# A change to a kernel

A Trainium2 kernel in Tile. Each change is traced through the code before it is run; then its result is given, and at the end why.

## The inputs

From the reference program:

~~~python
kernel_name = 'mk_conv_seq_d2_conv_nchw384_70bf76'
~~~

The reference program's inputs, by name, type and shape:

~~~text
x: float32 [8, 384, 32, 32]
L0_conv_w_qkv: float32 [1152, 384]
L0_conv_b_qkv: float32 [1152]
L0_conv_w_proj: float32 [384, 384]
L0_conv_b_proj: float32 [384]
L0_conv_g1: float32 [384]
L0_conv_beta1: float32 [384]
L0_conv_g2: float32 [384]
L0_conv_beta2: float32 [384]
L0_conv_w_fc1: float32 [1536, 384]
L0_conv_b_fc1: float32 [1536]
L0_conv_w_fc2: float32 [384, 1536]
L0_conv_b_fc2: float32 [384]
L1_conv_dw_w: float32 [384, 1, 7, 7]
L1_conv_dw_b: float32 [384]
L1_conv_ln_w: float32 [384]
L1_conv_ln_b: float32 [384]
L1_conv_w1: float32 [384, 1536]
L1_conv_b1: float32 [1536]
L1_conv_grn_gamma: float32 [1536]
L1_conv_grn_beta: float32 [1536]
L1_conv_w2: float32 [1536, 384]
L1_conv_b2: float32 [384]
~~~

## The kernel

This version passes the check below. Parts that the changes do not touch are left out, as marked.

~~~python
import heapq
from contextlib import ExitStack
import concourse.bass as bass
import concourse.tile as tile
from concourse import mybir
from concourse._compat import with_exitstack
from concourse.masks import make_identity
F32 = mybir.dt.float32
AF = mybir.ActivationFunctionType
ALU = mybir.AluOpType
AX = mybir.AxisListType
P = 128
B, C, H, W = 8, 384, 32, 32
N = H * W
CT = C // P
HEADS, HD = 8, 48
NP = HEADS // 2
HID = 4 * C
HT = HID // P
KS, PAD = 7, 3
HP, WP = H + 2 * PAD, W + 2 * PAD
NH = N // 2
KT = N // P
VW = HD + 1
# ... lines 25 to 30 stand in the diff
SUM_LOW, SUM_HIGH = 1e-25, 1e25
FORMS = (
    "-a11-a12+a31",
    "+a21+a22+a31+a32",
    "-a21-a22+a33",
    "a32",
    "+a21+a22+a31",
    "-a11-a12-a33",
    "+a11+a12",
    "+a22-a23-a33",
    "+a11+a12+a13-a23-a33",
    "+a12+a21+a31",
    "a33",
    "-a12+a23+a33",
    "-a12",
    "-a12+a13-a33",
    "-a23-a33",
# ... lines 48 to 53 left out
_WIDTHS = [
    ("bqk", 2 * CT), ("bv", NP), ("bproj", CT), ("g1", CT), ("beta1", CT), ("g2", CT), ("beta2", CT),
    ("bfc1", HT), ("bfc2", CT), ("dww", CT * KS * KS), ("dwb", CT), ("lnw", CT), ("lnb", CT),
    ("b1", HT), ("gamma", HT), ("gbeta", HT), ("b2", CT),
]
VEC, _n = {}, 0
for _name, _w in _WIDTHS:
    VEC[_name] = (_n, _w)
    _n += _w
NVEC = _n
class Flow:
    def __init__(self):
        self.now, self.n, self.due, self.inside = 0.0, 0, [], False
    def pe(self, us):
        self.now += us
        if self.inside:
            return
        self.inside = True
        while self.due and self.due[0][0] <= self.now:
            at, _, chain, paced = heapq.heappop(self.due)
            self._step(chain, at, paced)
        self.inside = False
    def _step(self, chain, at, paced):
        wait = next(chain, None)
        if wait is not None:
            self.n += 1
            heapq.heappush(self.due, ((at if paced else self.now) + wait, self.n, chain, paced))
    def spawn(self, chain, paced=False):
        self._step(chain, self.now, paced)
        return chain
    def finish(self, chain):
        if chain is None:
            return
        self.due = [d for d in self.due if d[2] is not chain]
        heapq.heapify(self.due)
        inside, self.inside = self.inside, True
        for _ in chain:
            pass
        self.inside = inside
@with_exitstack
def block_kernel(
# ... lines 95 to 101 left out
    wfc1: bass.AP,
# ... lines 103 to 106 left out
):
    nc = tc.nc
    PSUM = bass.MemoryType.PSUM
    const = ctx.enter_context(tc.tile_pool(name="const", bufs=1))
    one = ctx.enter_context(tc.tile_pool(name="one", bufs=1))
    two = ctx.enter_context(tc.tile_pool(name="two", bufs=2))
    three = ctx.enter_context(tc.tile_pool(name="three", bufs=3))
    ring = ctx.enter_context(tc.tile_pool(name="ring", bufs=9))
    small = ctx.enter_context(tc.tile_pool(name="small", bufs=4))
    dram = ctx.enter_context(tc.tile_pool(name="dram", bufs=4, space=bass.MemoryType.DRAM))
    ps_s = ctx.enter_context(tc.tile_pool(name="ps_s", bufs=2, space=PSUM))
    ps_o = ctx.enter_context(tc.tile_pool(name="ps_o", bufs=4, space=PSUM))
# ... lines 119 to 124 stand in the diff
    def half(h):
        return slice(h * NH, (h + 1) * NH)
    def image_of(t, b):
        return t[b] if isinstance(b, int) else t[bass.ds(b, 1)].rearrange("o c n -> (o c) n")
    def load_x(b, tag, parts=2, engine=nc.sync):
        xt = one.tile([P, CT, N], F32, tag=tag, name=f"{tag}_{b}")
        src = image_of(x, b).rearrange("(c p) n -> p c n", p=P)
        for i in range(parts):
            cols = slice(i * N // parts, (i + 1) * N // parts)
            engine.dma_start(out=xt[:, :, cols], in_=src[:, :, cols])
        return xt
# ... lines 136 to 144 left out
    pad = const.tile([P, CT, HP, WP], F32, name="pad")
    v = const.tile([P, KT, HEADS * VW + 64 - VW], F32, name="v")
    attn = const.tile([P, NP, NH], F32, name="attn")
# ... lines 148 to 152 left out
    bfc1 = const.tile([P, HT], F32, name="bfc1_f")
    b1 = const.tile([P, HT], F32, name="b1_f")
    b2 = const.tile([P, CT], F32, name="b2_f")
    def col(name, i):
        at, width = VEC[name]
        assert i < width
        return vec[:, at + i : at + i + 1]
    def inner(ct):
        return pad[:, ct, PAD : PAD + H, PAD : PAD + W]
    def image(ap):
        return ap.rearrange("p (h w) -> p h w", h=H)
    def o_tile(name):
        return ps_o.tile([P, NH], F32, tag="o", name=name)
    def weighted(dst, part, name, k):
        if k == 0:
            nc.vector.tensor_scalar(dst, part, col(name, 0), None, ALU.mult)
        else:
            nc.vector.scalar_tensor_tensor(dst, part, col(name, k), dst, ALU.mult, ALU.add)
    def column_sums(ps, i, weights, rows=slice(0, P)):
        nc.tensor.matmul(out=ps[rows, i : i + 1], lhsT=weights, rhs=ones[:, 0:1], start=True, stop=True)
        flow.pe(0.2)
    def columns(name):
        at, width = VEC[name]
        return vec[:, at : at + width]
    class Weights:
        def __init__(self, plan, held=None):
            self.todo = list(plan)
# ... lines 180 to 188 left out
        def load(self):
            if self.todo and self.todo[0][0][0] == self.held:
                self.owed += 1
            elif self.todo:
                key, source = self.todo.pop(0)
                t = ring.tile([P, 6 * P], F32, tag="w", name="_".join(str(k) for k in key))
                if source is not None:
                    nc.sync.dma_start(out=t[:, : source.shape[1]], in_=source)
                self.tiles[key] = t.rearrange("p (k o) -> p k o", o=P)
        def at(self, *key):
            return self.tiles[key]
        def used(self, *key):
            del self.tiles[key]
            self.load()
    def chunk(w, c):
        return w[:, c * 6 * P : (c + 1) * 6 * P]
# ... lines 205 to 210 stand in the diff
        at = ((m - 1) * HT + 4 * (k - 1)) * P
        return w[:, at : at + 4 * P]
    def plan_thirds(name, w, sums):
        plan = []
        for i, form in enumerate(FORMS):
            plain = form[0] == "a"
            plan.append(((name, i), block_of(w, int(form[1]), int(form[2])) if plain else sums[:, i, :]))
        return plan
    def plan_fc2_fast(tag):
        return plan_thirds(f"fc2_{tag}", wfc2, s_fc2)
    def plan_qk(tag):
        return [((f"qk_{tag}", m), s_qk[:, m, :]) for m in range(CT)]
    def plan_w1(tag, fast=True):
        plan = []
        for i in range(NC):
            plan.append(((f"w1_{tag}", i, "A"), chunk(w1, i)))
            if fast:
                plan.append(((f"w1_{tag}", i, "S"), s_w1[:, i, :, :].rearrange("p j o -> p (j o)")))
        return plan
    def plan_w2(tag, fast=True):
        if fast:
            return plan_thirds(f"w2_{tag}", w2, s_w2)
        return [((f"w2_{tag}", a), chunk(w2, c)) for c, a in enumerate(RAW)]
    def linear(lhsT, rhs, nk, name):
        ps = ps_s.tile([P, N], F32, tag="s", name=name)
        for k in range(nk):
            for h in range(2):
                nc.tensor.matmul(
                    out=ps[:, half(h)],
                    lhsT=lhsT(k),
                    rhs=rhs(k)[:, half(h)],
# ... lines 242 to 244 left out
            flow.pe(2 * U)
        return ps
    def linear_half(lhsT, rhs, nk, h, name):
        ps = o_tile(name)
# ... lines 249 to 261 left out
    def other_table(dst, src, function, **kw):
        nc.scalar.activation(dst, src, function, **kw)
        table[0] = None
    def token_sums(t, name, fold, wait):
# ... lines 266 to 271 left out
        rows = [slice(0, 64), slice(64, P)]
        parts = [(fold, slice(0, width))]
        if fold == "columns":
            parts = [(j, slice(j * width // 2, (j + 1) * width // 2)) for j in range(2)]
        for j, cols in parts:
# ... lines 277 to 279 left out
        for j, cols in parts:
# ... lines 281 to 286 left out
    def layernorm(src, dst, h, eps, g, name, switch, spare=None, spaced=False, slow=1.0, fold=None, wait=3.4, gentle=False):
        cols = h if isinstance(h, slice) else half(h)
# ... lines 289 to 301 left out
        totals = yield from token_sums(a, f"{name}_sum{h}", fold, wait)
        yield 0.8
        for ct in range(CT):
# ... lines 305 to 312 left out
        for ct in range(CT):
# ... lines 314 to 322 left out
        totals = yield from token_sums(squares[0], f"{name}_var{h}", fold, wait)
# ... lines 324 to 332 left out
        for ct in range(CT):
# ... lines 334 to 339 left out
        tiles = [three.tile([P, 2, NH], F32, tag="p", name=f"{name}_{i}") for i in range(2)]
        return [t[:, j, :] for t in tiles for j in range(2)]
    def abreast(*args, places=averages, fold=True, wait=3.4, gentle=False, factor=1.4):
# ... lines 343 to 347 left out
        while chains:
            waits = []
            for chain in list(chains):
                wait = next(chain, None)
                if wait is None:
                    chains.remove(chain)
                else:
                    waits.append(wait)
# ... lines 356 to 365 left out
    def qk(b, xn, weights=None):
        big = one.tile([P, HT * N], F32, tag="big", name=f"qk_{b}")
        parts = big[:, : 2 * NP * N].rearrange("p (i m n) -> p i m n", i=2, m=NP)
        moves = [(own, other) for i in range(2) for own, other in pieces(lambda m: parts[:, i, m, :])]
        def finish(i, m, src, cols=slice(0, N)):
            at = i * CT + m
            bias = bqk[:, at : at + 1]
            nc.scalar.activation(parts[:, i, m, cols], src, AF.Identity, bias=bias, scale=1.0 if i else SCALE)
# ... lines 374 to 387 left out
        def plain(i, m):
            finish(i, m, linear(*args(i, m), f"qk_{b}_{i * CT + m}"))
            move(i, m)
        def fast(m):
            b11, b12, b21, b22, b31, b32 = (xn[:, s, half(n)] for s in range(CT) for n in range(2))
            t1, t2, t3, t4 = (attn[:, i, :] for i in range(4))
            a11, a12, a13, _, a22, a23 = (wqk_sb[:, k, i * CT + m, :] for i in range(2) for k in range(CT))
            sums = weights.at(f"qk_{b}", m)
            s1, s2, s3, s4 = (sums[:, k, :] for k in range(4))
            c11, c12, c21, c22 = (parts[:, i, m, half(n)] for i in range(2) for n in range(2))
# ... lines 398 to 401 left out
            def product(*pairs):
                bank = o_tile(f"qk_{b}_{m}")
                accumulate(bank, list(pairs))
                return bank
            def plus(dst, bank, part):
# ... lines 407 to 438 left out
    def values(b, xn, tiles=range(KT)):
# ... lines 440 to 452 left out
        for ct in range(CT):
# ... lines 454 to 466 left out
    def average(b, qh, m, outs, sums, backs):
# ... lines 468 to 472 left out
        at = (qh * NP + m) * 8
        part = sums[:, at : at + 8]
        rows = attn[HD : HD + 65 : 64, m, :]
# ... lines 476 to 498 left out
    def attention(b, xt, qT, kT, last_tile, ready, first):
        sums = two.tile([P, 2 * NP * 8], F32, tag="sums", name=f"sums_{b}")
        outs, chains, ps, backs = {}, {}, {}, ({}, {})
# ... lines 502 to 517 left out
        def product(qh, m, t, p):
            if t == 0:
                for i in range(2):
                    outs[i] = o_tile(f"o_{b}_{qh}_{m}_{i}")
            for i in range(2):
                keys = slice(64 * i, 64 * i + 64)
                for j in range(2):
                    at = (2 * m + j) * VW
                    nc.tensor.matmul(
                        out=outs[i][64 * j : 64 * j + 64, :],
                        lhsT=v[keys, t, at : at + 64],
                        rhs=p[keys, j, :],
                        start=(t == 0),
                        stop=(t == KT - 1),
                    )
            flow.pe(U)
            if t == KT - 1:
                chains[qh, m] = flow.spawn(average(b, qh, m, dict(outs), sums, backs[qh]))
        steps = [(qh, m, t) for qh in range(2) for m in ORDER for t in range(KT)]
        ln_table()
        ln = None
        for n in range(len(steps) + 2):
# ... lines 540 to 549 left out
            if n - 2 == len(steps) // 2 + 6:
                for chain in first:
                    flow.finish(chain)
                xn = one.tile([P, CT, N], F32, tag="xn", name=f"xn2_{b}")
# ... lines 554 to 558 left out
                ln = layernorm(xt, xn, 0, eps0, "g2", f"ln2_{b}", False, spaced=True, slow=slow, fold="columns", wait=4.5)
                ln = flow.spawn(ln)
# ... lines 561 to 570 left out
    def exact_attention(xt, qT, kT):
        nc.vector.memset(attn, 0.0)
        for qt in range(N // P):
            for m in range(NP):
                for j in range(2):
                    q0 = qt * P
                    head = 2 * m + j
                    rows = slice(64 * j, 64 * j + HD)
# ... lines 579 to 586 left out
                    p = three.tile([P, N], F32, tag="p", name=f"xp_{tag}")
                    rsum = small.tile([P, 1], F32, tag="rsum", name=f"xrsum_{tag}")
                    nc.scalar.activation(p, s, AF.Exp, bias=nmax, accum_out=rsum)
                    nc.vector.reciprocal(rsum, rsum)
                    nc.vector.tensor_scalar(p, p, rsum, None, ALU.mult)
                    pT = three.tile([P, KT, P], F32, tag="p", name=f"xpT_{tag}")
                    for g in range(2):
# ... lines 594 to 597 left out
                        nc.scalar.copy(pT[:, 4 * g : 4 * g + 4, :], ps)
                    o = o_tile(f"xo_{tag}")
                    orow = slice(64 * j, 64 * j + HD)
# ... lines 601 to 608 left out
                    nc.vector.tensor_copy(attn[orow, m, q0 % NH : q0 % NH + P], o[orow, :P])
            if (qt + 1) * P % NH == 0:
                for own, other in pieces(lambda k: attn[:, k, :]):
                    nc.sync.dma_start(out=other, in_=own)
                proj("x", xt, qt * P // NH)
    def gelu_half(hid, m, h, xn, weights, wname, name):
        w = weights.at(wname, m // CM)[:, m % CM * CT : (m % CM + 1) * CT, :]
        ps = linear_half(lambda k: w[:, k, :], lambda k: xn[:, k, :], CT, h, f"{name}_{h}_{m}")
        other_table(hid[:, m, half(h)], ps, AF.Gelu, bias=bfc1[:, m : m + 1])
    def difference(dst, more, less):
        nc.scalar.mul(dst, less, -1.0)
        nc.gpsimd.dma_start(out=dst, in_=more, accum_op=ALU.add)
    def pad_half(xt, r, n):
        rows = slice(n * H // 2, (n + 1) * H // 2)
        nc.scalar.copy(inner(r)[:, rows, :], xt[:, r, half(n)].rearrange("p (h w) -> p h w", w=W))
# ... lines 624 to 633 stand in the diff
            if m == 3 and rest:
# ... lines 635 to 649 stand in the diff
        by_thirds(xt, hid, e, True, weights, f"fc2_{tag}", bias, lambda r, n: pad_half(xt, r, n), f"fc2_{b}")
    def by_thirds(xt, hid, e, made, weights, wname, column, done, name):
        b11, b12, b21, b22, b31, b32 = (
            [hid[:, 4 * k + 2 * i : 4 * k + 2 * i + 2, half(n)] for i in range(2)] for k in range(3) for n in range(2)
        )
        c11, c12, c21, c22, c31, c32 = (xt[:, r, half(n)] for r in range(CT) for n in range(2))
        spare = three.tile([P, 2, NH], F32, tag="p", name=f"{name}_spare")
        count = iter(range(len(FORMS)))
        def product(pairs):
            n = next(count)
            if n % 2:
                bank = ps_s.tile([P, 2, NH], F32, tag="s", name=f"{name}_p{n}")[:, 0, :]
            else:
                bank = o_tile(f"{name}_p{n}")
            w = weights.at(wname, n)
            accumulate(bank, [(w[:, k, :], pairs[k // 2][:, k % 2, :]) for k in range(4)])
            weights.used(wname, n)
            return bank
        def copy(dst, bank):
            nc.scalar.copy(dst, bank)
            return dst
        def temporary(key):
            return two.tile([P, NH], F32, tag="r", name=f"{name}_{key}")
        def bias(r, dst, part):
            nc.vector.scalar_tensor_tensor(dst, part, column(r), dst, ALU.add, ALU.add)
        def op(dst, x, y, which=ALU.add):
            nc.vector.tensor_tensor(dst, x, y, which)
        def both_pairs(dst, x, y, which=ALU.add):
            for i in range(2):
                op(dst[i], x[i], y[i], which)
                yield 1.6
        def adding(dst, src):
            for i in range(2):
                nc.gpsimd.dma_start(out=dst[i], in_=src[i], accum_op=ALU.add)
        making_e = None if made else flow.spawn(both_pairs(e, b11, b12, ALU.subtract), paced=True)
        n16 = copy(spare[:, 0, :], product(b12))
        bias(2, c31, product(b21))
# ... lines 687 to 698 left out
        n17 = copy(spare[:, 1, :], product(f))
# ... lines 700 to 729 left out
        op(c12, p, c12)
        op(c11, n18, c11)
        op(n17, n18, n17)
        op(c22, n17, c22)
        done(1, 1)
        bias(1, c21, n17)
        op(c12, product(b32), c12)
        done(0, 1)
        flow.finish(making_d)
        p = product(d)
        op(c11, p, c11)
        done(0, 0)
        op(c21, p, c21)
        done(1, 0)
    def mlp_by_halves(b, xt, xn, weights, ln, rest, between):
        hid = one.tile([P, HT * N], F32, tag="big", name=f"hid_{b}").rearrange("p (m n) -> p m n", m=HT)
        for h in range(2):
            wa, wb = f"fc1_{b}_{h}", f"fc2_{b}_{h}"
            flow.finish(ln)
            for m in range(HT):
                gelu_half(hid, m, h, xn, weights, wa, f"fc1_{b}")
                if m % CM == CM - 1:
                    weights.used(wa, m // CM)
                if m == 5 and h == 0:
                    rest()
                    ln = flow.spawn(layernorm(xt, xn, 1, eps0, "g2", f"ln2_{b}", True, slow=2.0))
                if m == HT - 1 and h == 0:
                    between(0, -1, ln)
            for ct in range(CT):
                keys = RAW[2 * ct : 2 * ct + 2]
                tiles = [weights.at(wb, key)[:, k, :] for key in keys for k in range(6)]
                ps = linear_half(lambda k: tiles[k], lambda k: hid[:, k, :], HT, h, f"fc2_{b}_{ct}_{h}")
                for key in keys:
                    weights.used(wb, key)
                add_first(xt, ct, h, ps)
                pad_half(xt, ct, h)
                between(h, ct)
    def keep(b, xt):
# ... lines 768 to 777 stand in the diff
                yield 1.0
# ... lines 779 to 800 stand in the diff
                        while quiet:
                            yield 1.0
                        yield 3.0
                    t = three.tile([P, NH], F32, tag="res", bufs=4, name=f"tap_{ct}_{i}_{h}")
                    y0 = dy + h * H // 2
                    window = pad[:, ct, y0 : y0 + H // 2, dx : dx + W]
                    tap = col("dww", ct * KS * KS + i)
                    nc.scalar.mul(t.rearrange("p (h w) -> p h w", w=W), window, tap)
                    nc.gpsimd.dma_start(out=acc[:, ct, half(h)], in_=t, accum_op=ALU.add)
                    yield us
            taken[ct] = flow.now + 8.0
        yield 8.0
        taken.clear()
    def block_differences(acc):
        b11, b12, b21, b22 = (acc[:, s, half(n)] for s in range(2) for n in range(2))
        t1, t2, t3, t4 = (attn[:, i, :] for i in range(4))
        yield 3.0
        for dst, one_, other in ((t1, b12, b11), (t2, b22, t1), (t3, b22, b12), (t4, b21, t2)):
            nc.vector.tensor_tensor(dst, one_, other, ALU.subtract)
            yield 1.2
    def grn_up(b, acc, weights, tag):
        y = one.tile([P, HT * N], F32, tag="big", name=f"y_{b}").rearrange("p (m n) -> p m n", m=HT)
        gx = small.tile([P, HT], F32, tag="gx", name=f"gx_{b}")
        b11, b12, b21, b22, b31, b32 = (acc[:, s, half(n)] for s in range(CT) for n in range(2))
        t1, t2, t3, t4 = (attn[:, i, :] for i in range(4))
        wa = f"w1_{tag}"
        spent = {}
        def finish(m):
            other_table(y[:, m, :], y[:, m, :], AF.Gelu, bias=b1[:, m : m + 1])
# ... lines 830 to 833 left out
        for i in range(HT // 2):
            j = i + HT // 2
            raw, sums = weights.at(wa, i, "A"), weights.at(wa, i, "S")
            a11, a12, a13, a22, a23 = (raw[:, k, :] for k in range(5))
            s1, s2, s3, s4 = (sums[:, k, :] for k in range(4))
            spent[i] = ps_s.tile([P, 2, NH], F32, tag="s", name=f"h_{b}_{i}_5")
            p5 = spent[i][:, 0, :]
            c11, c12, c21, c22 = (y[:, m, half(n)] for m in (i, j) for n in range(2))
            def product(*pairs):
                bank = o_tile(f"h_{b}_{i}")
                accumulate(bank, list(pairs))
                return bank
            def plus(dst, bank, part):
# ... lines 847 to 877 left out
    def grn_down_straight(b, y, kept, weights, tag, index, todo):
        rows = [r for r, _ in todo]
        res = []
# ... lines 881 to 883 left out
                t = three.tile([P, NH], F32, tag="res", bufs=4, name=f"res_{b}_{r}_{part.start}")[:, : part.stop - part.start]
                nc.sync.dma_start(out=t, in_=kept[r * P : (r + 1) * P, part])
                res.append(t)
        for _ in range(3):
# ... lines 888 to 904 left out
    LAST = [slice(i * W, j * W) for i, j in ((0, 13), (13, 22), (22, 32))]
    def places():
# ... lines 907 to 909 left out
        spans_a = [(flat(one.tile([P, CT, N], F32, tag="xn", name="y_xn")), 6), (flat(v), 6)]
# ... lines 911 to 914 left out
        def at(k, part):
            if part.start == 0:
                return a[k]
            return b[k][:, part.start - na : part.stop - na]
        return at
    def last_up(acc, y, n, gx, weights):
        part, wa = LAST[n], f"w1_{B - 1}_{n}"
# ... lines 922 to 933 left out
    def grn_scale(b, gx, weights, tag, y=None):
        other_table(gx, gx, AF.Sqrt)
        yield 6.5
        ps = o_tile(f"gxsum_{b}")
# ... lines 938 to 956 left out
    def scaled(b, w, key, spare=False):
# ... lines 958 to 977 left out
    def after(first, chain, us=0):
        if us:
            yield us
        while first is not None and first.gi_frame is not None:
            yield 1.0
        yield from chain
# ... lines 984 to 986 left out
    def folds(weights):
# ... lines 988 to 996 left out
        ps = o_tile("bv_f")
        for head in range(HEADS):
            j, m = head % 2, head // 2
            column_sums(ps, m, t[:, head * HD : (head + 1) * HD], slice(64 * j, 64 * j + HD))
        for j in range(2):
            rows = slice(64 * j, 64 * j + HD)
            nc.vector.tensor_tensor(bv[rows, :], ps[rows, :NP], columns("bv")[rows, :], ALU.add)
# ... lines 1004 to 1006 left out
        ps = o_tile("bfc1")
        for m in range(HT):
            column_sums(ps, m, u[:, m * P : (m + 1) * P])
        nc.vector.tensor_tensor(bfc1, ps[:, :HT], columns("bfc1"), ALU.add)
        ps = o_tile("bout")
        for ct in range(CT):
# ... lines 1013 to 1021 left out
    def prepare(weights, aside):
        def blocks(name):
            t = one.tile([P, CT, N], F32, tag="acc", name=name).rearrange("p c n -> p (c n)")
            return t.rearrange("p (j k o) -> p j k o", j=4, o=P)
        def sums(t):
            a11, a21, a22, a12 = (t[:, j] for j in range(4))
            nc.vector.tensor_tensor(a22, a21, a22, ALU.add)
            nc.vector.tensor_tensor(a21, a11, a21, ALU.subtract)
            nc.vector.tensor_tensor(a11, a22, a11, ALU.subtract)
            nc.vector.tensor_tensor(a12, a12, a11, ALU.subtract)
        order = ("S2", "S3", "S1", "S4")
        def load_blocks(w, name, *which):
            t = one.tile([P, CT, N], F32, tag="acc", name=name).rearrange("p c n -> p (c n)")
# ... lines 1035 to 1042 stand in the diff
            nc.vector.tensor_tensor(dst, x, y, ALU.subtract)
        def add(dst, x, y):
# ... lines 1045 to 1051 stand in the diff
            add(a23, a23, a33)
            add(a11, a11, a12)
            keep_form(6, a11)
            sub(a31, a31, a11)
            keep_form(0, a31)
            yield 2.0
            add(x, a11, a13)
            sub(x, x, a23)
            keep_form(8, x)
            nc.vector.scalar_tensor_tensor(y, a11, -1.0, a33, ALU.mult, ALU.subtract)
            keep_form(5, y)
            yield 2.0
            sub(z, a23, a12)
            keep_form(11, z)
            sub(a13, a13, a12)
            sub(a13, a13, a33)
            keep_form(13, a13)
            yield 2.0
            nc.vector.tensor_scalar(a12, a12, -1.0, None, ALU.mult)
# ... lines 1071 to 1080 stand in the diff
            add(a12, a12, a21)
            add(a12, a12, a31)
            keep_form(9, a12)
            yield 2.0
            add(a22, a21, a22)
            sub(a33, a33, a22)
            keep_form(2, a33)
            add(a22, a22, a31)
            keep_form(4, a22)
            add(a32, a32, a22)
            keep_form(1, a32)
        def shift_through_w1():
            for i in range(0, HT // 2, CT):
                t = one.tile([P, CT, N], F32, tag="xn", name=f"w1_lnb_{i}").rearrange("p c n -> p (c n)")
# ... lines 1095 to 1098 left out
                for r, order in enumerate(((0, 1, 2), (5, 3, 4))):
                    dst = t[:, :, order[0], :]
                    nc.vector.tensor_scalar(dst, dst, col("lnb", 0), None, ALU.mult)
                    for k in (1, 2):
                        nc.vector.scalar_tensor_tensor(dst, t[:, :, order[k], :], col("lnb", k), dst, ALU.mult, ALU.add)
                yield 5.0
                ps = ps_s.tile([P, N], F32, tag="s", name=f"b1_{i}")
                for r, a in enumerate((0, 5)):
# ... lines 1107 to 1110 left out
        def shift_through_w2():
            for r in range(CT):
# ... lines 1113 to 1117 left out
                for s in range(2):
                    g = columns("gbeta")[:, s * h : (s + 1) * h].unsqueeze(2).to_broadcast((P, h, P))
                    nc.vector.tensor_tensor(t[:, s], t[:, s], g, ALU.mult)
# ... lines 1121 to 1124 left out
                ps = ps_s.tile([P, N], F32, tag="s", name=f"b2_{r}")
                column_sums(ps, 0, t[:, 0, 0, :])
                nc.vector.tensor_tensor(b2[:, r : r + 1], ps[:, :1], col("b2", r), ALU.add)
        if aside:
            yield from shift_through_w1()
            return
        t = one.tile([P, CT, N], F32, tag="acc", name="qk_sums").rearrange("p c n -> p (c n)")
# ... lines 1132 to 1136 left out
        sub(t[:, 3], a12, t[:, 1])
        for j in range(4):
            nc.gpsimd.dma_start(out=s_qk[:, :, j * P : (j + 1) * P], in_=t[:, j])
        yield from forms("fc2", wfc2, s_fc2)
        weights.release()
        t = blocks("w1_sums")
        tiles = w1.rearrange("p (i a o) -> p i a o", a=6, o=P)
        for j, a in enumerate((0, 5, 3, 1)):
            nc.gpsimd.dma_start(out=t[:, j], in_=tiles[:, :, a, :])
        yield 22.0
        sums(t)
# ... lines 1148 to 1153 stand in the diff
        n = N // 4
        chains = [layernorm(xn, xn, slice(i * n, (i + 1) * n), eps0, "g1", "ln1_0", False) for i in range(4)]
        for step in range(2 * 3 + 9):
            for i, chain in enumerate(chains):
                if 0 <= step - 2 * i < 8:
                    next(chain, None)
            if step >= 8 and step % 2 == 0:
                i = (step - 8) // 2
                values(0, xn, range(2 * i, 2 * i + 2))
    def main():
        nc.gpsimd.memset(ones, 1.0)
# ... lines 1165 to 1168 left out
        xn = load_x(0, "xn", 4)
        nc.scalar.dma_start(out=vec, in_=vecs)
        load_wqkv(nc.scalar, nc.sync)
        nc.sync.dma_start(out=wproj_sb, in_=wproj.rearrange("p (c o) -> p c o", c=CT))
        ln_table()
        first_values(xn)
        nc.gpsimd.memset(bv, 0.0)
        nc.gpsimd.memset(pad, 0.0)
        nc.gpsimd.memset(low, 1.0)
        nc.gpsimd.memset(high, 1.0)
        make_identity(nc, ident)
        xt = load_x(0, "x", engine=nc.gpsimd)
# ... lines 1181 to 1187 stand in the diff
            plan += plan_w1(b - 1, b < B - 1)
            if b == B - 1:
                plan += plan_w1(f"{b}_0", False)
            plan += plan_w2(b - 1, b < B - 1)
            if b < B - 1:
                plan += plan_qk(b + 1)
        plan += plan_w1(f"{B - 1}_1", False) + plan_w1(f"{B - 1}_2", False)
        plan += plan_w2(f"{B - 2}_b", False)[4:] + plan_w2(B - 1, False)
        weights = Weights(plan, "fc2_0")
        t = three.tile([P, 2, NH], F32, tag="p", name="wqk_beta1").rearrange("p a n -> p (a n)")[:, : 2 * C]
        for k in range(CT):
            weighted(t, wqk_sb[:, k, :, :].rearrange("p m o -> p (m o)"), "beta1", k)
        ps = o_tile("bqk")
# ... lines 1201 to 1203 left out
        nc.vector.tensor_scalar(bqk[:, :CT], bqk[:, :CT], SCALE, None, ALU.mult)
        state = {"help": None, "xn": xn, "conv": None, "acc": None, "norm1": None, "norm3": None}
        kept = {}
        def start_conv(b, us, *first):
            acc = state["acc"] = one.tile([P, CT, N], F32, tag="acc", name=f"acc_{b}")
            taken = {}
            state["conv"] = flow.spawn(convolution(acc, us, first, taken=taken), paced=True)
            state["help"] = flow.spawn(help_convolution(acc, 2.7, taken), paced=True)
        def conv_norm(b, ln):
            if b > 0:
                acc = state["acc"]
                how = dict(wait=5.0) if b < B - 1 else dict(wait=3.4, factor=2.4)
                norm = abreast(acc, acc, eps1, "lnw", f"ln3_{b - 1}", True, **how)
                if b < B - 1:
                    norm = sequence(norm, block_differences(acc))
                state["norm3"] = flow.spawn(after(ln, after(state["help"], after(state["conv"], norm))))
        def next_norms(b):
# ... lines 1221 to 1223 left out
            if b + 1 < B:
# ... lines 1225 to 1236 left out
        def last_norm(part, slow):
            return layernorm(last, last, part, eps1, "lnw", f"ln3_{B - 1}", True, slow=slow)
        ready = [], []
        def last_convolution(h, ct, ln=None):
            if ct < 0:
                conv_norm(B - 1, ln)
                next_norms(B - 1)
                return
            ready[h].append(ct)
            if ct == 0:
                rows = (LAST[0].stop // W, H) if h else (0, LAST[0].stop // W)
                conv = convolution(last, 0.86 if h else 0.66, (), *rows, ready[h])
                state["conv"] = flow.spawn(after(state["conv"], conv), paced=True)
                if h == 0:
                    state["norm_a"] = flow.spawn(after(state["conv"], last_norm(LAST[0], 2.6)))
        for b in range(B):
            if b == 0:
                folding = flow.spawn(after(None, folds(weights), 8))
                preparing = flow.spawn(after(None, prepare(weights, False), 4))
                aside = flow.spawn(after(folding, prepare(weights, True), 4))
            q_and_k = qk(b, state["xn"], weights if b else None)
            ln2, rest, xn = attention(b, xt, *q_and_k, (folding, aside) if b == 0 else ())
            if b < B - 1:
                mlp(b, xt, xn, weights, b, ln2, rest, lambda: next_norms(b), lambda ln: conv_norm(b, ln))
            else:
                acc = state["acc"]
                mlp_by_halves(b, xt, xn, weights, ln2, rest, last_convolution)
            kept[b] = keep(b, xt)
            if b + 1 < B:
                acc = state["acc"]
            if b == 0:
                xt = load_x(b + 1, "x")
                flow.finish(preparing)
                start_conv(b, 1.6, (9, 1.65), (17, 4.4))
                next_values(1)
                continue
            if b < B - 1:
                xt = load_kept(b - 1, kept.pop(b - 1))
# ... lines 1275 to 1281 stand in the diff
                quiet.append("w2")
                grn_down(b - 1, y, xt, weights, b - 1, b - 1)
                quiet.clear()
                xt = load_x(b + 1, "x")
            else:
                norm_b = flow.spawn(after(state["conv"], last_norm(LAST[1], 1.0)))
                norm_c = flow.spawn(after(norm_b, last_norm(LAST[2], 1.2)))
                y, gx = grn_up_straight(b - 1, acc, weights, b - 1)
                scale = flow.spawn(grn_scale(b - 1, gx, weights, b - 1))
                flow.finish(state["norm_a"])
                sums = small.tile([P, CT, HT], F32, tag="gx_last", bufs=1, name="gx_last")
                y_last = places()
                last_up(last, y_last, 0, sums, weights)
                flow.finish(scale)
                halves = lambda k, part: y[:, k, part]
                blocks = [(r, half(n)) for r in range(CT) for n in range(2)]
# ... lines 1298 to 1301 left out
        last_up(last, y_last, 1, sums, weights)
        flow.finish(norm_c)
        for key in RAW[4:]:
            scaled(B - 2, weights.at(f"w2_{B - 2}_b", key), key, True)
        last_up(last, y_last, 2, sums, weights)
        gx = sums[:, 0, :]
        for i in range(1, CT):
            nc.vector.tensor_tensor(gx, gx, sums[:, i, :], ALU.add)
        scale = flow.spawn(grn_scale(B - 1, gx, weights, B - 1))
        grn_down_straight(*args, f"{B - 2}_b", B - 2, blocks[-1:])
        flow.finish(scale)
        blocks = [(r, part) for r in range(CT) for part in LAST]
        grn_down_straight(B - 1, y_last, kept[B - 1], weights, B - 1, B - 1, blocks)
# ... lines 1315 to 1317 left out
    def exact_path():
        load_wqkv(nc.scalar, nc.scalar)
        with tc.For_i(0, B) as b:
# ... lines 1321 to 1328 left out
            xn = one.tile([P, CT, N], F32, tag="xn", name="xn2_x")
            flow.finish(layernorm(xt, xn, 0, eps0, "g2", "ln2_x", True))
            ln = layernorm(xt, xn, 1, eps0, "g2", "ln2_x", True)
            mlp("x", xt, xn, weights, "x", ln, None)
            kept = keep("x", xt)
            acc = one.tile([P, CT, N], F32, tag="acc", name="acc_x")
# ... lines 1335 to 1344 left out
    ps = o_tile("n_fine")
# ... lines 1346 to 1352 left out
def _vectors(i):
# ... lines 1354 to 1363 left out
    parts = {
# ... lines 1365 to 1369 left out
        "g2": tiles(i["L0_conv_g2"]),
        "beta2": tiles(i["L0_conv_beta2"]),
        "bfc1": tiles(i["L0_conv_b_fc1"]),
# ... lines 1373 to 1383 left out
def _arrays(i):
    import numpy as np
    def rows(a):
# ... lines 1387 to 1407 left out
def kernel(**inputs):
# ... lines 1409 to 1413 left out
    for name, a in _arrays(inputs).items():
        a = np.ascontiguousarray(a)
        arrays[f"in_{name}"] = a
        args.append(nc.dram_tensor(f"in_{name}", a.shape, mybir.dt.from_np(a.dtype), kind="ExternalInput").ap())
    args.append(nc.dram_tensor("out_y", (B, C, N), F32, kind="ExternalOutput").ap())
# ... lines 1419 to 1422 left out
~~~

## The check

Each version is built for the chip and then run in the instruction-level simulator with its race detector on. The run must end, and the outputs must be finite and agree with the reference within bounds. A version can fail by a data race, a semaphore race, a deadlock, NaN or inf, wrong values, a read of memory that it has not written, or a refusal by the build. The simulator fills memory that was never written with NaN and refuses most reads of bytes that still belong to an earlier tile. Tile gives a tile its slot at its first write; tiles of one tag take their slots in the order in which the code first writes them, while other ready work may be reordered; a deadlock over slots is found when the kernel is built. The race detector takes semaphore waits and drains, with what follows from them, as order. Queue order serves between TensorE's matmuls and transposes, except in the row-tile case below; on another engine it does not order a compute instruction's write after an earlier compute instruction's read, whatever the distance. It also counts as data races, when nothing orders them, two engines on one PSUM bank and 32-partition quadrant, reads included; two matmuls from different row tiles of one tiling mode into one bank and quadrant; and two Pool instructions in which different Q7 cores both read or both write the same 16 partitions, the cores being counted from each operand's start partition. A wait on an engine's compute instruction covers its earlier compute instructions. Most reads of SBUF or PSUM bytes last written under another tensor's name are refused, padding included.

## Change 1, to the kernel above

~~~diff
--- before.py
+++ after.py
@@ -25,6 +25,7 @@
 CM = 2
 NC = HT // CM
 U = 0.857
+FAST = 2
 HELPED = 7
 SCALE = HD ** -0.5
 EPS0, EPS1, GRN_EPS = 1e-5, 1e-6, 1e-6
@@ -119,6 +120,7 @@
     flow = Flow()
     quiet = []
     s_fc2 = dram.tile([P, len(FORMS), 4 * P], F32, tag="s_fc2", bufs=1, name="s_fc2")
+    s_fc1 = dram.tile([P, 4, len(FORMS), P], F32, tag="s_fc1", bufs=1, name="s_fc1")
     s_w2 = dram.tile([P, len(FORMS), 4 * P], F32, tag="s_w2", bufs=1, name="s_w2")
     s_qk = dram.tile([P, CT, 4 * P], F32, tag="s_qk", bufs=1, name="s_qk")
     s_w1 = dram.tile([P, HT // 2, 4, P], F32, tag="s_w1", bufs=1, name="s_w1")
@@ -205,6 +207,12 @@
     RAW = ("A11", "A12", "A21", "A22", "A31", "A32")
     def plan_fc1(tag):
         return [((f"fc1_{tag}", c), chunk(wfc1, c)) for c in range(NC)]
+    def plan_fc1_fast(tag):
+        plan = []
+        for g in range(FAST):
+            for i, (k, l) in enumerate(((0, 6), (6, 12), (12, 15))):
+                plan.append(((f"fc1f_{tag}", g, i), s_fc1[:, g, k:l, :].rearrange("p i o -> p (i o)")))
+        return plan
     def plan_fc2(tag):
         return [((f"fc2_{tag}", a), chunk(wfc2, c)) for c, a in enumerate(RAW)]
     def block_of(w, m, k):
@@ -624,10 +632,91 @@
     def add_first(xt, r, n, bank):
         dst = xt[:, r, half(n)]
         nc.vector.scalar_tensor_tensor(dst, bank, col("bfc2", r), dst, ALU.add, ALU.add)
+    def quarter(i, base=0):
+        return slice(base + i * NH // 2, base + (i + 1) * NH // 2)
+    def quarter_sums(xn, t):
+        b11, b12, b21, b22, b31, b32 = (xn[:, k, quarter(n, NH)] for k in range(3) for n in range(2))
+        e, f, h, e2, g, f2, h2, g2, f3, d = t
+        minus = ((e, b11, b12), (f, e, b21), (h, e, b31), (f3, f2, g2), (d, g2, b31))
+        plus = ((e2, h, b12), (g, b22, f), (f2, f, b12), (h2, h, b32), (g2, g, b32))
+        for n, (dst, x, y) in enumerate(minus[:3] + plus + minus[3:]):
+            nc.vector.tensor_tensor(dst, x, y, ALU.subtract if n < 3 or n > 7 else ALU.add)
+            if n % 2:
+                yield 1.0
+    def fc1_group(hid, group, xn, sums, weights, wname, name, late):
+        b12, b21, b22, b31, b32 = (xn[:, k, quarter(n, NH)] for k, n in ((0, 1), (1, 0), (1, 1), (2, 0), (2, 1)))
+        e, f, h, e2, g, f2, h2, g2, f3, d = sums
+        right = (b12, b21, e, b22, f, h, e2, g, b31, f2, h2, g2, f3, b32, d)
+        m = 3 * group
+        c11, c12, c21, c22, c31, c32 = (hid[:, m + r, quarter(n, NH)] for r in range(3) for n in range(2))
+        r = two.tile([P, NH], F32, tag="r", name=f"{name}_n{group}")
+        n16, n17 = (r[:, quarter(i)] for i in range(2))
+        def bank(key, wide=False):
+            tag = f"{name}_{group}_{key}"
+            return (ps_s.tile([P, 2, NH], F32, tag="s", name=tag)[:, 0, :] if wide else o_tile(tag))[:, : NH // 2]
+        def product(i, ps, more=False):
+            w = weights.at(wname, group, i // 6)[:, i % 6, :]
+            nc.tensor.matmul(out=ps, lhsT=w, rhs=right[i], start=not more, stop=True)
+            flow.pe(U / 2)
+            return ps
+        def op(dst, x, y, which=ALU.add):
+            nc.vector.tensor_tensor(dst, x, y, which)
+        def lately():
+            if late:
+                late.pop(0)()
+        def gelu(r):
+            dst = hid[:, m + r, half(1)]
+            return lambda: other_table(dst, dst, AF.Gelu, bias=bfc1[:, m + r : m + r + 1])
+        y = product(6, bank("y"))
+        nc.scalar.copy(c11, y)
+        t = product(2, bank("t"))
+        nc.scalar.mul(c21, t, -1.0)
+        x = product(0, bank("x", True))
+        nc.scalar.copy(n16, x)
+        z = product(10, bank("z"))
+        product(5, y, True)
+        lately()
+        product(1, t, True)
+        op(n16, y, n16)
+        x = product(3, bank("u", True))
+        op(c32, x, n16)
+        v_ = product(12, bank("v"))
+        op(c32, c32, z, ALU.subtract)
+        x = product(4, bank("w", True))
+        lately()
+        op(n17, x, n16)
+        op(c31, t, n17)
+        product(13, y, True)
+        nc.scalar.copy(c12, y)
+        op(c12, c12, z, ALU.subtract)
+        op(c12, c12, v_)
+        lately()
+        product(11, v_, True)
+        x = product(14, bank("q", True))
+        op(c11, v_, c11)
+        product(9, v_, True)
+        op(c21, x, c21)
+        product(7, z, True)
+        product(8, x, True)
+        op(n17, v_, n17, ALU.subtract)
+        op(c22, z, n17)
+        op(c21, c21, n17)
+        op(c11, x, c11)
+        for i in range(3):
+            weights.used(wname, group, i)
+        while late:
+            lately()
+        late += [gelu(2), gelu(1), gelu(0)]
     def mlp(b, xt, xn, weights, tag, ln, rest, before_fc2=None, behind_ln=None):
         hid = one.tile([P, HT * N], F32, tag="big", name=f"hid_{b}").rearrange("p (m n) -> p m n", m=HT)
+        wa = f"fc1_{tag}"
+        fast = FAST if isinstance(b, int) and b > 0 else 0
+        if fast:
+            sums = [three.tile([P, 2, NH], F32, tag="p", name=f"fc1_t_{b}")[:, i // 2, quarter(i % 2)] for i in range(4)]
+            for j in range(3):
+                t = three.tile([P, NH], F32, tag="res", bufs=4, name=f"fc1_t_{b}_{j}")
+                sums += [t[:, quarter(i)] for i in range(2)]
         e = [three.tile([P, 2, NH], F32, tag="p", name=f"fc2_e_{b}_{i}") for i in range(2)]
-        wa = f"fc1_{tag}"
         flow.finish(ln)
         for m in range(HT):
             gelu_half(hid, m, 0, xn, weights, wa, f"fc1_{b}")
@@ -635,15 +724,49 @@
                 rest()
                 slow = 1.2 if b == 1 else 1.0
                 ln = flow.spawn(layernorm(xt, xn, 1, eps0, "g2", f"ln2_{b}", True, slow=slow))
+                making = flow.spawn(after(ln, quarter_sums(xn, sums), 1)) if fast else None
                 behind_ln(ln)
+            if fast and m < 3 * fast and m % CM == CM - 1:
+                weights.used(wa, m // CM)
         flow.finish(ln)
-        for m in range(HT):
+        def difference_of(i):
+            two_tiles = hid[:, 2 * i : 2 * i + 2, :]
+            difference(e[i], two_tiles[:, :, half(0)], two_tiles[:, :, half(1)])
+        if fast:
+            flow.finish(making)
+            plain = iter(range(3 * fast, HT))
+            late = []
+            for g in range(fast):
+                for _ in range(2):
+                    m = next(plain)
+                    gelu_half(hid, m, 1, xn, weights, wa, f"fc1_{b}")
+                    if m % CM == CM - 1:
+                        weights.used(wa, m // CM)
+                fc1_group(hid, g, xn, sums, weights, f"fc1f_{tag}", f"fc1_{b}", late)
+                if g == 1:
+                    late.append(lambda: difference_of(0))
+                if g == 2:
+                    late.append(lambda: difference_of(1))
+            for m in plain:
+                if late:
+                    late.pop(0)()
+                gelu_half(hid, m, 1, xn, weights, wa, f"fc1_{b}")
+                if late:
+                    late.pop(0)()
+                if m % CM == CM - 1:
+                    weights.used(wa, m // CM)
+            for do in late:
+                do()
+            if fast < 2:
+                difference_of(0)
+            if fast < 3:
+                difference_of(1)
+        for m in range(0 if not fast else HT, HT):
             gelu_half(hid, m, 1, xn, weights, wa, f"fc1_{b}")
             if m % CM == CM - 1:
                 weights.used(wa, m // CM)
             if m in (3, 5):
-                two_tiles = hid[:, m - 3 : m - 1, :]
-                difference(e[(m - 3) // 2], two_tiles[:, :, half(0)], two_tiles[:, :, half(1)])
+                difference_of((m - 3) // 2)
         if before_fc2:
             before_fc2()
         bias = lambda r: col("bfc2", r)
@@ -768,10 +891,20 @@
         kept = dram.tile([C, N], F32, tag="kept", name=f"kept_{b}")
         nc.sync.dma_start(out=kept.rearrange("(c p) n -> p c n", p=P), in_=xt)
         return kept
+    TAPS = [KS * PAD + PAD] + [i for i in range(KS * KS) if i % KS != PAD and i != KS * PAD + PAD - 1]
+    TAPS += [KS * PAD + PAD - 1] + [i for i in range(KS * KS) if i % KS == PAD and i != KS * PAD + PAD]
+    def inside(dy, dx, y0, y1):
+        rows = slice(max(y0, PAD - dy), min(y1, H + PAD - dy))
+        return rows, slice(max(0, PAD - dx), min(W, W + PAD - dx))
+    def size(dy, dx, y0, y1):
+        rows, cols = inside(dy, dx, y0, y1)
+        return 120 + (rows.stop - rows.start) * (cols.stop - cols.start)
     def convolution(acc, us, first=(), y0=0, y1=H, ready=tuple(range(CT)), taken=None):
         done = [0] * CT
         ct, n = None, 0
         taps = KS * KS - (HELPED if taken is not None else 0)
+        shares = [size(*divmod(i, KS), y0, y1) for i in TAPS[:taps]]
+        shares = [taps * s / sum(shares) for s in shares]
         while min(done) < taps:
             left = [c for c in ready if done[c] < taps and not (taken and taken.get(c, 0) > flow.now)]
             if not left:
@@ -779,22 +912,24 @@
                 continue
             ct = min([c for c in left if c != ct] or left, key=lambda c: done[c])
             i = done[ct]
-            dy, dx = divmod(i, KS)
-            window = pad[:, ct, dy + y0 : dy + y1, dx : dx + W]
-            dst = image(acc[:, ct, :])[:, y0:y1, :]
-            tap = col("dww", ct * KS * KS + i)
+            share = shares[i]
+            dy, dx = divmod(TAPS[i], KS)
+            rows, cols = inside(dy, dx, y0, y1)
+            window = inner(ct)[:, rows.start + dy - PAD : rows.stop + dy - PAD, cols.start + dx - PAD : cols.stop + dx - PAD]
+            dst = image(acc[:, ct, :])[:, rows, cols]
+            tap = col("dww", ct * KS * KS + TAPS[i])
             if i == 0:
                 nc.vector.tensor_scalar(dst, window, tap, col("dwb", ct), ALU.mult, ALU.add)
             else:
                 nc.vector.scalar_tensor_tensor(dst, window, tap, dst, ALU.mult, ALU.add)
             done[ct] += 1
             n += 1
-            yield next((early for m, early in first if n <= m), us)
+            yield share * next((early for m, early in first if n <= m), us)
     def help_convolution(acc, us, taken):
         yield 8.0
         for ct in reversed(range(CT)):
             taken[ct] = float("inf")
-            for i in range(KS * KS - HELPED, KS * KS):
+            for i in TAPS[KS * KS - HELPED :]:
                 dy, dx = divmod(i, KS)
                 for h in range(2):
                     if quiet:
@@ -1035,8 +1170,15 @@
             parts = []
             for j, (m, k) in enumerate(which):
                 parts.append(t[:, j * 4 * P : (j + 1) * 4 * P])
-                nc.gpsimd.dma_start(out=parts[j], in_=block_of(w, m, k))
+                load_block(parts[j], w, m, k)
             return parts
+        def load_block(dst, w, m, k):
+            if w is wfc1:
+                dst = dst.rearrange("p (g o) -> p g o", o=P)
+                src = w.rearrange("p (g m k o) -> p g m k o", m=3, k=3, o=P)[:, :, m - 1, k - 1, :]
+            else:
+                src = block_of(w, m, k)
+            nc.gpsimd.dma_start(out=dst, in_=src)
         def spare(name):
             return three.tile([P, NH], F32, tag="res", bufs=4, name=name)
         def sub(dst, x, y):
@@ -1045,7 +1187,10 @@
             nc.vector.tensor_tensor(dst, x, y, ALU.add)
         def forms(name, w, store):
             def keep_form(i, t):
-                nc.gpsimd.dma_start(out=store[:, i, :], in_=t)
+                if w is wfc1:
+                    nc.gpsimd.dma_start(out=store[:, :, i, :], in_=t.rearrange("p (g o) -> p g o", o=P))
+                else:
+                    nc.gpsimd.dma_start(out=store[:, i, :], in_=t)
             a11, a12, a31, a33, a13, a23 = load_blocks(w, f"{name}_a", (1, 1), (1, 2), (3, 1), (3, 3), (1, 3), (2, 3))
             x, y, z = (spare(f"{name}_{k}") for k in "xyz")
             yield 16.0
@@ -1071,10 +1216,15 @@
             keep_form(12, a12)
             nc.vector.tensor_scalar(a23, a23, -1.0, None, ALU.mult)
             keep_form(14, a23)
+            if w is wfc1:
+                nc.vector.tensor_scalar(a33, a33, -1.0, None, ALU.mult)
+                keep_form(10, a33)
             a21, a22, a31, a32, a33, a12 = load_blocks(w, f"{name}_b", (2, 1), (2, 2), (3, 1), (3, 2), (3, 3), (1, 2))
             x, y = spare(f"{name}_v"), spare(f"{name}_w")
-            nc.gpsimd.dma_start(out=x, in_=block_of(w, 2, 3))
+            load_block(x, w, 2, 3)
             yield 25.0
+            if w is wfc1:
+                keep_form(3, a32)
             add(x, x, a33)
             sub(y, a22, x)
             keep_form(7, y)
@@ -1148,6 +1298,7 @@
         yield 4.0
         for j, key in enumerate(order):
             nc.gpsimd.dma_start(out=s_w1[:, :, int(key[1]) - 1, :], in_=t[:, j])
+        yield from forms("fc1", wfc1, s_fc1)
         yield from shift_through_w2()
         yield from forms("w2", w2, s_w2)
     def first_values(xn):
@@ -1181,7 +1332,7 @@
         plan = plan_fc1(0) + plan_fc2_fast(0) + plan_qk(1)
         for b in range(1, B):
             if b < B - 1:
-                plan += plan_fc1(b) + plan_fc2_fast(b)
+                plan += plan_fc1(b) + plan_fc1_fast(b) + plan_fc2_fast(b)
             else:
                 for h in range(2):
                     plan += plan_fc1(f"{b}_{h}") + plan_fc2(f"{b}_{h}")
@@ -1275,7 +1426,7 @@
             flow.finish(state["norm3"])
             if b < B - 1:
                 y, gx = grn_up(b - 1, acc, weights, b - 1)
-                start_conv(b, 1.65 if b == B - 2 else 1.7, (26, 2.2), (27, 9.0), (35, 4.4))
+                start_conv(b, 1.55 if b == B - 2 else 1.58, (26, 2.1), (27, 9.0), (35, 4.4))
                 scale = flow.spawn(grn_scale(b - 1, gx, weights, b - 1, y))
                 next_values(b + 1)
                 flow.finish(scale)
~~~

### Trace

1. Hunks in order.
- `FAST = 2`.
- DRAM tile `s_fc1` [128, 4, 15, 128].
- `plan_fc1_fast`: six ring tiles per image.
- `quarter`, `quarter_sums`, `fc1_group`: 256-column matmuls into `o` and `s` banks, with `r` scratch.
- `mlp`: `sums` views on tags `p` and `res`, earlier `weights.used`, a new loop for token half 1.
- `TAPS`, `inside`, `size`, `convolution`, `help_convolution`: clipped taps in a new order.
- `load_block`, and the fc1 cases of `forms`.
- A `forms("fc1", ...)` call in `prepare`.
- The plan, and new pacing numbers.

2. Storage of the forms. Does each of the 15 have a writer? The first half keeps 6, 0, 8, 5, 11, 13, 12, 14 and now 10; the second keeps 3, 7, 9, 2, 4, 1. That is all fifteen. Form 10 is stored as -a33, negated after `keep_form(5, y)` and after the additions that need +a33. Form 3 is kept before `add(a32, a32, a22)`. The view `(g m k o)` with m=3, k=3 gives g=4, matching the chunk layout, where `m % CM * CT` selects the tile. Shapes are [128, 4, 128] on both sides.

3. Reads of `s_fc1` before its writes? The ring has 9 slots. After the last fc2_0 tile is used, nine tiles ahead are qk(1) (3) and fc1(1) (6), so the first `fc1f_1` load comes with the first qk use of image 1. `flow.finish(preparing)` stands earlier, at the end of b=0. The initial number of loads is in left-out lines; a ring of nine cannot sensibly hold more. The order of store before load holds.

4. Ring indices. Sources are 768, 768 and 384 columns. Product 14 reads tile 14//6 = 2, block 14%6 = 2, columns 256 to 383, which are loaded. Key names agree: `fc1f_{tag}` with g and i. In half 0, chunks 0 to 2 are released at m = 1, 3, 5; half 1 uses chunks 3, 4, 5 at m = 7, 9, 11. No released key is read again.

5. Algebra of `fc1_group`. The operands are e=b11-b12, f=e-b21, h=e-b31, e2=b11-b31, g=b22+f, f2=b11-b21, h2=h+b32, g2=g+b32, f3=f2-g2, d=g2-b31. The subtract choice `n < 3 or n > 7` fits 3 + 5 + 2 entries. After P6+P5+P0, n16 = a31·b12 - a33·h. Then c32 = P3 + n16 - P10 = a31·b12 + a32·b22 + a33·b32, with P10 = -a33·h2. c31 = t + n17 gives a31·b11 + a32·b21 + a33·b31. c12 gives a11·b12 + a12·b22 + a13·b32. c22, c21 and c11 also close by the same expansion. Values are right on paper.

6. Space for the operands. Question: how many `p` tiles hold e, f, h, e2? The line is `sums = [three.tile([P, 2, NH], F32, tag="p", name=f"fc1_t_{b}")[:, i // 2, quarter(i % 2)] for i in range(4)]`. The call stands inside the element expression, so it is evaluated for i = 0, 1, 2, 3. Four separate tiles result, each used for one 256-column quarter: (0, 0:256), (0, 256:512), (1, 0:256), (1, 256:512). The indices would fit within one tile, but nothing shares one.

The pool is `three = ctx.enter_context(tc.tile_pool(name="three", bufs=3))`, and this tag is given no `bufs` of its own. So four tiles of tag `p` compete for three slots. By contrast the `res` tiles have `t = three.tile(...)` outside the inner list: three tiles for six quarters, against bufs=4.

7. Must all four live together? Run `quarter_sums` for b=1. n=0 writes e and takes a slot. n=1 writes f, n=2 writes h. n=3 is `(e2, h, b12)`: e2 is the fourth tile and needs a slot released by an earlier `p` tile.
- Tile e is read by `product(2, ...)` in groups 0 and 1.
- Tile f is read by `product(4, ...)` in both groups.
- Tile h is read by e2's own instruction, by h2 and by `product(5, ...)`.

None can be released until those matmuls are done, even if every older `p` tile has already gone.

8. Can scheduling run those matmuls before e2 exists? Group 0 begins `y = product(6, bank("y"))`, and right[6] is e2. Bank y has tag `o`. The next, `t = product(2, bank("t"))`, also has tag `o`, and first writes of one tag keep code order, so t cannot be written before y. y waits for e2. Product 5 accumulates into that same y after P6. Product 4 goes to `bank("w", True)` of tag `s`, with two buffers: x and u come before it, and x's reader `op(n16, y, n16)` needs y, so its slot stays taken. Group 1 reads e and f again behind the same tags.

The cycle is closed: e2's write waits for a release of e, f or h; each release waits for a matmul behind P6; P6 waits for e2. No order of other ready work breaks it.

9. Does any condition skip this? `fast = FAST if isinstance(b, int) and b > 0 else 0` gives 2 for b = 1 to 6, and the main path calls `mlp` with those integers for b < B-1. The code is emitted whatever data arrive. The two `e` tiles for fc2 want further slots of the same tag later; that only adds pressure.

10. Remaining places. In `convolution`, TAPS[0] is the centre tap 24, whose window covers the whole row range, so each accumulator element is initialised with the bias before clipped taps add to it. TAPS counts 1 + 41 + 1 + 6 = 49, with no repeats. For dy=0, y0=0, rows are 3 to 32 and the source rows 0 to 29, inside the image. `help_convolution` uses the true tap number in both window and weight column. These close.

11. PSUM and operands. Each bank view is 256 fp32 columns within one bank, VectorE adds take at most one PSUM input (`op(c31, t, n17)`, `op(c21, x, c21)`), and `t`, `z`, `v_` continue their group with start=False on the same columns. The Trainium skill's rule that a group without a clearing first matmul inherits stale bits is met, since each bank's first product has start=True.

12. Weighing. The algebra, storage and taps hold. Four simultaneously needed tiles on a three-slot tag form a cycle on every schedule, met when the kernel is scheduled and so ahead of any simulated fault. The forecast is a slot deadlock found at build time.

Verdict before the run: it deadlocks (chance of passing: 4 in 100).

### Result

The version deadlocked.

~~~text
DeadlockException: Deadlock detected!
Tile fc1_t_1_3230 (needed by I-3386, InstTensorTensor from kernel.py::643) is waiting for a slot of tag 'p' of pool 'three' (bufs=3); all of that tag's slots are held by fc1_t_1_3227, fc1_t_1_3228, fc1_t_1_3229.
Tile fc2_1_1_3458 (needed by I-3459, InstDMACopy from kernel.py::198) is waiting for a slot of tag 'w' of pool 'ring' (bufs=9); all of that tag's slots are held by fc1_1_4_1975, fc1_1_5_1984, fc1f_1_0_0_2105, fc1f_1_0_1_2152, fc1f_1_0_2_2218, fc1f_1_1_0_3258, fc1f_1_1_1_3309, fc1f_1_1_2_3332, fc2_1_0_3411.
If the tiles on a line above must be live at the same time, raise bufs= for their tag or give some of them another tag.
  line 1570, in kernel: with tile.TileContext(nc) as tc:
~~~

## Trying a fix

Steps 6 to 8 found it: on the line for tag 'p' (bufs=3), fc1_t_1_3227 to 3229 are e, f and h, and fc1_t_1_3230 is e2. The ring line (bufs=9) is weight prefetch waiting behind them. One shared tile with four quarters suffices.

~~~diff
--- before.py
+++ after.py
@@ -713,5 +713,6 @@
         fast = FAST if isinstance(b, int) and b > 0 else 0
         if fast:
-            sums = [three.tile([P, 2, NH], F32, tag="p", name=f"fc1_t_{b}")[:, i // 2, quarter(i % 2)] for i in range(4)]
+            first_sums = three.tile([P, 2, NH], F32, tag="p", name=f"fc1_t_{b}")
+            sums = [first_sums[:, i // 2, quarter(i % 2)] for i in range(4)]
             for j in range(3):
                 t = three.tile([P, NH], F32, tag="res", bufs=4, name=f"fc1_t_{b}_{j}")
~~~

One slot of 'p' now holds e, f, h and e2 in disjoint quarters, so e2 no longer waits for P6. The first fc2 difference is emitted after group 1's last reader, so the two fc2 tiles can follow in three slots. The risk is the convolution norm, whose left-out lines likely take slots of 'p' or 'res', where three of four 'res' tiles are held, and any data fault that the deadlock hid. The slot count favours a pass. Chance of passing: 77 in 100.

The patched version stopped with an error in the simulator.

~~~text
RuntimeError: I-3423: start=False matmul into fc1_1_0_y_3411 outside an open accumulation group in that PSUM bank (none started, already stopped, or the data belongs to another group): missing start=True?
~~~

### A second try, on top of the first

The first cause was right and the deadlock is gone; another fault that it hid shows. The message's fc1_1_0_y_3411 is bank y of group 0, image 1. `product(6, bank("y"))` issues `start=not more, stop=True`, so P6 opens and closes its group; `product(5, y, True)` then issues start=False into a stopped group. The line of the change at fault is that matmul, with the seven calls that pass True: products 5, 1, 13, 11, 9, 7 and 8. Five of them follow a read of the bank's running value, and two follow a group already stopped. This repair ends a group before each read and never resumes it. Leaving groups open across reads would rest on a simulator rule not printed, so each product gets its own bank, and VectorE adds the sums, keeping fifteen products.

~~~diff
--- before.py
+++ after.py
@@ -655,7 +655,7 @@
             tag = f"{name}_{group}_{key}"
             return (ps_s.tile([P, 2, NH], F32, tag="s", name=tag)[:, 0, :] if wide else o_tile(tag))[:, : NH // 2]
-        def product(i, ps, more=False):
+        def product(i, ps):
             w = weights.at(wname, group, i // 6)[:, i % 6, :]
-            nc.tensor.matmul(out=ps, lhsT=w, rhs=right[i], start=not more, stop=True)
+            nc.tensor.matmul(out=ps, lhsT=w, rhs=right[i], start=True, stop=True)
             flow.pe(U / 2)
             return ps
@@ -675,8 +675,9 @@
         nc.scalar.copy(n16, x)
         z = product(10, bank("z"))
-        product(5, y, True)
+        y = product(5, bank("y5"))
         lately()
-        product(1, t, True)
-        op(n16, y, n16)
+        t = product(1, bank("t1"))
+        op(c12, y, c11)
+        op(n16, c12, n16)
         x = product(3, bank("u", True))
         op(c32, x, n16)
@@ -687,18 +688,24 @@
         op(n17, x, n16)
         op(c31, t, n17)
-        product(13, y, True)
-        nc.scalar.copy(c12, y)
+        op(c31, c31, c21, ALU.subtract)
+        y = product(13, bank("y13"))
+        op(c12, y, c12)
         op(c12, c12, z, ALU.subtract)
         op(c12, c12, v_)
+        op(c11, v_, c11)
+        op(n17, v_, n17, ALU.subtract)
         lately()
-        product(11, v_, True)
+        v_ = product(11, bank("v11"))
         x = product(14, bank("q", True))
         op(c11, v_, c11)
-        product(9, v_, True)
+        op(n17, v_, n17)
+        v_ = product(9, bank("v9"))
         op(c21, x, c21)
-        product(7, z, True)
-        product(8, x, True)
-        op(n17, v_, n17, ALU.subtract)
+        op(c11, x, c11)
+        y = product(7, bank("z7"))
+        x = product(8, bank("q8", True))
+        op(n17, v_, n17)
         op(c22, z, n17)
+        op(c22, y, c22)
         op(c21, c21, n17)
         op(c11, x, c11)
~~~

Every group now holds one matmul with start and stop, so none is resumed. The sums expand to the old ones: c12 carries P6+P5, c31 gains P2 by subtracting c21, and n17 ends as P12+P11+P9 less its old value. At most four 'o' banks of a group are live, and each frees without a later one. The risks are rounding from more additions, slots shared with the norm chains, and a fault elsewhere that these two hid. A pass is likelier. Chance of passing: 77 in 100.

The patched version passed the check.

The patch cures both faults for the check; it was not run on a chip. Seven products give up accumulating in PSUM, for eight more VectorE operations and one ScalarE copy fewer. The second cause's "Five of them follow a read" is false: all seven do, and all resume a stopped group. "each frees without a later one" is false: z waits for v9. The norm's slots were a guess at left-out lines.

## Why change 1 failed

The rule of the first fault is from the code and message: tiles live together may not exceed their tag's slots. Before the change, the printed lines of `mlp` and `by_thirds` took three tiles of tag `p`, the two `e` tiles and `spare`, for `bufs=3`.

The rule of the second fault is from the simulator's message: a matmul with start=False, issued as here, needs an accumulation group still open in its bank, and stop=True ends that group. `by_thirds` takes a bank for each product and never returns to it, so it did not meet this rule.

On trn2 the Trainium skill gives the last-matmul flag no observable effect, and a matmul without the first flag adds wherever the written-bit is set. The second refusal is therefore about the simulator's record of groups, not about a sum shown to go wrong on a chip.

On a chip. The build stops while the instructions are being ordered, so no program exists and nothing reaches a chip.

The trace in hindsight. The forecast was right, by the right cause. Steps 6 to 8 decided it. Step 8 is false in one place: "x's reader `op(n16, y, n16)` needs y, so its slot stays taken". The x bank is read by `nc.scalar.copy(n16, x)`, which does not read y; `op(n16, y, n16)` reads y and n16. So this ground does not show group 0's product 4 to be stuck. The cycle stands without it, through product 2, product 5 and group 1.

Step 11 is false where it says that `t`, `z` and `v_` "continue their group with start=False": `stop=True` had ended each group, which the first try's run showed. Step 3's initial load count rested on left-out lines; the patched version passed with that order of loads unchanged.

To carry over. When a change takes tiles from a shared tag inside a list comprehension, count how many `tile()` calls it makes and compare those that must be live together with the tag's `bufs`, which is the pool's if the tag is given none of its own. Follow whether a release depends on an instruction that reads the tile still waiting. Where a matmul adds to a bank, check its stop flag as well as its start flag: a start=False matmul issued as here is refused by the simulator once its group has been stopped.
